# A change to a kernel

A Trainium2 kernel in Tile for eight cores. Each change is traced through the code before it is run; then its result is given, and at the end why.

## The inputs

From the reference program:

~~~python
kernel_name = 'mk_conv_preact_d2_conv_nhwc64_r2_232b6f'
~~~

The reference program's inputs, by name, type and shape, before any split over the cores:

~~~text
x: bfloat16 [8, 128, 128, 32]
L0_conv_w15: bfloat16 [5, 5, 96, 32]
L0_conv_b15: bfloat16 [32]
L0_conv_w25: bfloat16 [5, 5, 32, 32]
L0_conv_b25: bfloat16 [32]
L0_conv_w13: bfloat16 [3, 3, 96, 32]
L0_conv_b13: bfloat16 [32]
L0_conv_w23: bfloat16 [3, 3, 32, 32]
L0_conv_b23: bfloat16 [32]
L0_conv_w12: bfloat16 [2, 2, 96, 32]
L0_conv_b12: bfloat16 [32]
L0_conv_w22: bfloat16 [2, 2, 32, 32]
L0_conv_b22: bfloat16 [32]
L0_conv_wd1: bfloat16 [3, 3, 32, 32]
L0_conv_bd1: bfloat16 [32]
L0_conv_wd2: bfloat16 [3, 3, 32, 32]
L0_conv_bd2: bfloat16 [32]
L0_conv_wd3: bfloat16 [3, 3, 32, 32]
L0_conv_bd3: bfloat16 [32]
L0_conv_wca: bfloat16 [1, 1, 32, 96]
L0_conv_bca: bfloat16 [96]
L0_conv_wcb: bfloat16 [3, 3, 128, 32]
L0_conv_bcb: bfloat16 [32]
L0_conv_bn_gamma: bfloat16 [32]
L0_conv_bn_beta: bfloat16 [32]
L0_conv_bn_mean: bfloat16 [32]
L0_conv_bn_var: bfloat16 [32]
L0_conv_whf: bfloat16 [1, 1, 96, 32]
L0_conv_bhf: bfloat16 [32]
L1_conv_codebook: bfloat16 [512, 32]
~~~

## The kernel

This version passes the check below.

~~~python
import numpy as np
import concourse.bass as bass
import concourse.tile as tile
from concourse import mybir
AF = mybir.ActivationFunctionType
ALU = mybir.AluOpType
AX = mybir.AxisListType
F32 = mybir.dt.float32
F16 = mybir.dt.float16
BF16 = mybir.dt.bfloat16
I32 = mybir.dt.int32
U32 = mybir.dt.uint32
U16 = mybir.dt.uint16
def input_shard_spec():
    return {"x": (("core_a", "core_b", "hbm"), None, None, None)}
LAYOUT16 = {}
LAYOUT32 = {}
def _consts():
    p = np.arange(128)
    c = p % 32
    b = p // 32
    eye32 = (c[:, None] == c[None, :]).astype(np.float32)
    parts16 = []
    def add16(name, a):
        a = np.asarray(a, np.float32).reshape(128, -1)
        off = sum(q.shape[1] for q in parts16)
        LAYOUT16[name] = (off, a.shape[1])
        parts16.append(a)
    vl = np.zeros((128, 64))
    vh = np.zeros((128, 64))
    for h2 in range(64):
        vl[2 * h2, h2] = vl[2 * h2 + 1, h2] = 0.5
        vh[2 * h2, h2], vh[2 * h2 + 1, h2] = -0.5, 0.5
    add16("VL", vl)
    add16("VH", vh)
    add16("ID", np.eye(128))
    sgn = np.array([[1, -1, -1, 1], [1, -1, 1, -1], [1, 1, -1, -1], [1, 1, 1, 1]], np.float32)
    m1 = np.zeros((128, 128))
    for pb in range(4):
        for pos in range(4):
            for ch in range(32):
                m1[32 * pb + ch, 32 * pos + ch] = 0.5 * sgn[pos, pb]
    add16("M1", m1)
    m3 = np.zeros((128, 4, 128))
    for g in range(4):
        for pos in range(4):
            for ch in range(32):
                m3[32 * g + ch, g, 32 * pos + ch] = 0.5
    add16("M3", m3)
    sel = np.zeros((128, 2, 64))
    for pos in range(4):
        i, j = pos // 2, pos % 2
        for ch in range(32):
            sel[32 * pos + ch, i, 32 * j + ch] = 1
    add16("SEL", sel)
    ca = np.zeros((128, 128))
    ca[p % 32 == 0] = 1
    ca[p % 32 == 1] = 4096
    add16("CA", ca)
    add16("CB", np.full((128, 128), 128.0))
    add16("CC", np.full((128, 128), 1.0 / 32.0))
    add16("RB", np.full((128, 512), -3072.0))
    add16("RC", np.tile(np.where(np.arange(512) < 256, np.arange(512) / 512.0, 0.5), (128, 1)))
    k16 = np.concatenate(parts16, 1).astype(np.float16)
    parts32 = []
    def add32(name, a):
        a = np.asarray(a, np.float32).reshape(128, -1)
        off = sum(q.shape[1] for q in parts32)
        LAYOUT32[name] = (off, a.shape[1])
        parts32.append(a)
    add32("A", 0.25 * eye32)
    add32("B", 0.5 * eye32 * (b[:, None] == 0))
    add32("ONES", np.ones((128, 128)))
    add32("NHALF", np.full((128, 128), -0.5))
    add32("eps3", np.full((128, 1), 1e-3))
    add32("pm5", np.full((128, 1), -0.5))
    add32("pp5", np.full((128, 1), 0.5))
    add32("nm2", np.where(b == 0, -2.0, 0.0))
    add32("mhl", np.where(b >= 2, 1.0, 0.0))
    add32("slh", np.where(b < 2, -0.5, 0.5))
    add32("mh", np.where(c == 0, 1.0, 0.0))
    add32("mB", np.where(c == 1, 3072.0, 0.0))
    k32 = np.concatenate(parts32, 1).astype(np.float32)
    return k16, k32
def kernel(tc, ins, outs):
    nc = tc.nc
    PSUM = bass.MemoryType.PSUM
    k16, k32 = _consts()
    d16 = nc.inline_tensor(k16)
    d32 = nc.inline_tensor(k32)
    V, S, G, T = nc.vector, nc.scalar, nc.gpsimd, nc.tensor
    I = {k.replace("L0_conv_", "").replace("L1_conv_", ""): v for k, v in ins.items()}
    mm = T.matmul
    pools = []
    def pool(name, **kw):
        cm = tc.tile_pool(name=name, **kw)
        p = cm.__enter__()
        pools.append(cm)
        return p
    sp = pool("sb", bufs=1)
    dp = pool("db", bufs=2)
    def sb(name, shape, dt):
        return sp.tile(shape, dt, name=name)
    xs = sp.tile([128, 4096], BF16, tag="big0", name="xs")
    xv = I["x"][0].rearrange("h w c -> h (w c)")
    c16 = sb("c16", list(k16.shape), F16)
    c32 = sb("c32", list(k32.shape), F32)
    def K16(n):
        o, l = LAYOUT16[n]
        return c16[:, o:o + l]
    def K32(n):
        o, l = LAYOUT32[n]
        return c32[:, o:o + l]
    TB = {5: 0, 3: 25, 2: 34}
    w1r = sb("w1r", [128, 38, 32], BF16)
    vec = sb("vec", [16, 128], BF16)
    w2 = sb("w2", [128, 38, 32], BF16)
    wd = sb("wd", [128, 27, 32], BF16)
    wca = sb("wca", [128, 128], BF16)
    wcb = sb("wcb", [128, 9, 32], BF16)
    whf = sb("whf", [128, 32], BF16)
    cbn = sb("cbn", [128, 4, 32], BF16)
    V.memset(vec[:], 40.0)
    V.memset(w1r[0:32], 0.0)
    V.memset(wca[:, 0:32], 0.0)
    V.memset(whf[0:32], 0.0)
    nc.sync.dma_start(xs[:, 0:1024], xv[:, 0:1024])
    nc.scalar.dma_start(c16[:, :256], d16[:, :256])
    nc.scalar.dma_start(xs[:, 1024:2048], xv[:, 1024:2048])
    nc.sync.dma_start(xs[:, 2048:3072], xv[:, 2048:3072])
    nc.scalar.dma_start(xs[:, 3072:4096], xv[:, 3072:4096])
    nc.sync.dma_start(c32[:], d32[:])
    for k in (5, 3, 2):
        nc.scalar.dma_start(w1r[32:128, TB[k]:TB[k] + k * k, :], I["w1%d" % k].rearrange("a b i o -> i (a b) o"))
    names = ["b15", "b13", "b12", "b25", "b23", "b22", "bd1", "bd2", "bd3", "bcb", "bn_gamma", "bn_beta", "bn_mean", "bn_var", "bhf"]
    for r, n in enumerate(names):
        nc.sync.dma_start(vec[r:r + 1, :].rearrange("p (q c) -> p q c", q=4), I[n][:].unsqueeze(0).broadcast_to([4, 32]).unsqueeze(0))
    nc.sync.dma_start(vec[15:16, 32:128], I["bca"][:].unsqueeze(0))
    nc.sync.dma_start(cbn[:], I["codebook"].rearrange("(k p) c -> p k c", p=128))
    for k in (5, 3, 2):
        for q in range(4):
            nc.sync.dma_start(w2[32 * q:32 * q + 32, TB[k]:TB[k] + k * k, :], I["w2%d" % k].rearrange("a b i o -> i (a b) o"))
    nc.sync.dma_start(c16[:, 256:], d16[:, 256:])
    for l in range(3):
        for q in range(4):
            nc.sync.dma_start(wd[32 * q:32 * q + 32, 9 * l:9 * l + 9, :], I["wd%d" % (l + 1)].rearrange("a b i o -> i (a b) o"))
    for q in range(4):
        nc.sync.dma_start(wca[32 * q:32 * q + 32, 32:128], I["wca"][0, 0])
    nc.sync.dma_start(wcb[:], I["wcb"].rearrange("a b i o -> i (a b) o"))
    nc.sync.dma_start(whf[32:128], I["whf"][0, 0])
    def border(eng, t, p):
        R, C = t.shape[-2], t.shape[-1]
        eng.memset(t[:, 0:p, :], 0.0)
        eng.memset(t[:, R - p:R, :], 0.0)
        eng.memset(t[:, p:R - p, 0:p], 0.0)
        eng.memset(t[:, p:R - p, C - p:C], 0.0)
    H = sb("H", [128, 68, 68], F16)
    border(G, H, 2)
    Y = {k: sb("Y%d" % k, [128, 20, 68], F16) for k in (5, 3, 2)}
    for k in (5, 3, 2):
        border(G, Y[k], 2)
    D1 = sb("D1", [128, 8, 4, 68], F16)
    D2 = sb("D2", [128, 20, 68], F16)
    D3 = sb("D3", [128, 8, 4, 68], F16)
    border(G, D2, 2)
    for t in (D1, D3):
        G.memset(t[:, 0:2], 0.0)
        G.memset(t[:, 6:8], 0.0)
        G.memset(t[:, :, :, 0:2], 0.0)
        G.memset(t[:, :, :, 66:68], 0.0)
    P = sb("P", [128, 66, 66], F16)
    border(G, P, 1)
    def powr(out, a, e):
        G.tensor_tensor(out, a, K32("pm5" if e < 0 else "pp5"), op=ALU.pow)
    lh = sp.tile([128, 64, 2, 32], F16, tag="big1", name="lh")
    xp = xs[:].rearrange("h (w j c) -> h w j c", j=2, c=32)
    for q in range(4):
        sl = slice(16 * q, 16 * q + 16)
        V.tensor_tensor(lh[:, sl, 0, :], xp[:, sl, 0, :], xp[:, sl, 1, :], op=ALU.add)
        V.tensor_tensor(lh[:, sl, 1, :], xp[:, sl, 1, :], xp[:, sl, 0, :], op=ALU.subtract)
    st = sb("st", [128, 8, 6], F32)
    vt = sb("vt", [128, 16], F32)
    with tc.tile_pool(name="ps1", bufs=1, space=PSUM) as pp:
        for q in range(8):
            ps = pp.tile([128, 512], F32, tag="dw", bufs=5, name="dw")
            for w in range(8):
                w2i = 8 * q + w
                for bd in range(4):
                    mm(ps[32 * bd:32 * bd + 32, 64 * w:64 * w + 64], lh[:, w2i, bd // 2, :], K16("VH" if bd % 2 else "VL"),
                       start=(w == 0), stop=(w == 7), skip_group_check=True)
            S.activation(H[:, 2:66, 2 + 8 * q:10 + 8 * q].rearrange("p h w -> p w h"), ps[:].rearrange("p (w h) -> p w h", w=8), AF.Identity)
            V.bn_stats(st[:, q, :], ps[:])
        mv = sb("mv", [128, 2], F32)
        V.bn_aggr(mv[:], st[:])
        ex = sb("ex", [128, 1], F32)
        V.scalar_tensor_tensor(ex[:], mv[:, 0:1], mv[:, 0:1], mv[:, 1:2], op0=ALU.mult, op1=ALU.add)
        pst = pp.tile([128, 2], F32, tag="sm", bufs=2, name="pst")
        mm(pst[:, 0:1], K32("A"), ex[:], start=True, stop=True, skip_group_check=True)
        mm(pst[:, 1:2], K32("B"), mv[:, 0:1], start=True, stop=True, skip_group_check=True)
        sm = sb("sm", [128, 2], F32)
        V.tensor_copy(sm[:], pst[:])
        vv = sb("vv", [128, 1], F32)
        V.scalar_tensor_tensor(vv[:], sm[:, 1:2], sm[:, 1:2], sm[:, 0:1], op0=ALU.mult, op1=ALU.subtract)
        V.tensor_scalar(vv[:], vv[:], -1.0, 1e-5, op0=ALU.mult, op1=ALU.add)
        rs = sb("rs", [128, 1], F32)
        powr(rs[:], vv[:], -0.5)
        w1 = sb("w1", [128, 38, 32], F16)
        V.tensor_scalar(w1[:, 0:25], w1r[:, 0:25], rs[:], None, op0=ALU.mult)
        V.tensor_scalar(w1[:, 25:38], w1r[:, 25:38], rs[:], None, op0=ALU.mult)
    def lrelu(dst, u):
        V.scalar_tensor_tensor(dst, u, 0.3, u, op0=ALU.mult, op1=ALU.max)
    hs = sb("hs", [128, 1], F32)
    hfn = sp.tile([128, 64, 64], F16, tag="big2", name="hfn")
    dg = sb("dg", [128, 1], F32)
    M1s = sb("M1s", [128, 128], F16)
    M2 = sb("M2", [128, 4, 32], F16)
    bhp = sb("bhp", [128, 1], F32)
    bds = sb("bds", [128, 3], F32)
    sg = sb("sg", [128, 2], F32)
    vb = sb("vb", [128, 1], F32)
    def small():
        V.tensor_scalar(hs[:], sm[:, 1:2], K32("nm2"), rs[:], op0=ALU.mult, op1=ALU.mult)
        G.tensor_scalar(hfn[:], H[:, 2:66, 2:66], rs[:], hs[:], op0=ALU.mult, op1=ALU.add)
        V.tensor_scalar(dg[:], K32("mhl"), rs[:], 1.0, op0=ALU.mult, op1=ALU.add)
        V.tensor_scalar(M1s[:], K16("M1"), dg[:], None, op0=ALU.mult)
        for q in range(4):
            V.tensor_scalar(M2[:, q, :], whf[:], -0.5 if q < 2 else 0.5, None, op0=ALU.mult)
        V.tensor_scalar(bhp[:], vt[:, 14:15], K32("slh"), None, op0=ALU.mult)
        for l, e in enumerate((3, 5, 7)):
            V.tensor_scalar(bds[:, l:l + 1], vt[:, 6 + l:7 + l], 2.0 ** -e, None, op0=ALU.mult)
        V.tensor_tensor(vb[:], vt[:, 13:14], K32("eps3"), op=ALU.add)
        powr(vb[:], vb[:], -0.5)
        V.tensor_tensor(sg[:, 0:1], vb[:], vt[:, 10:11], op=ALU.mult)
        V.tensor_tensor(sg[:, 1:2], vt[:, 9:10], vt[:, 12:13], op=ALU.subtract)
        V.tensor_scalar(sg[:, 1:2], sg[:, 1:2], sg[:, 0:1], vt[:, 11:12], op0=ALU.mult, op1=ALU.add)
    cbT = sb("cbT", [128, 512], F32)
    cbq = sb("cbq", [128, 512], F32)
    tab = sb("tab", [128, 1536, 2], BF16)
    cmx = sb("cmx", [128, 2], F32)
    cm = sb("cm", [128, 1], F32)
    def codebook(pp):
        cbr = sb("cbr", [128, 4, 4, 32], BF16)
        for q in range(4):
            V.tensor_copy(cbr[:, :, q, :], cbn[:])
        cbe = sb("cbe", [128, 4, 2, 8, 16], BF16)
        for q in range(8):
            G.tensor_copy(cbe[:, :, :, q, :], cbn[:].rearrange("p k (q e) -> p k e q", e=2))
        zc = pp.tile([128, 4, 512], F32, tag="z", bufs=1, name="zc")
        pc = zc[:, 0]
        for k in range(4):
            mm(pc[:, 128 * k:128 * k + 128], cbr[:, k].rearrange("p q c -> p (q c)"), K16("ID"), start=(k == 0), stop=(k == 3), skip_group_check=True)
        V.tensor_copy(cbT[:], pc)
        V.tensor_tensor(cbq[:], cbT[:], cbT[:], op=ALU.mult)
        V.tensor_tensor(cbT[:, 256:], cbT[:, 256:], cbT[:, :256], op=ALU.subtract)
        G.memset(tab[:, 0:512], 0.0)
        G.memset(tab[:, 1024:1536], 0.0)
        for e in range(2):
            pt = zc[:, 1 + e]
            for k in range(4):
                mm(pt[:, 128 * k:128 * k + 128], cbe[:, k, e].rearrange("p q c -> p (q c)"), K16("ID"), start=(k == 0), stop=(k == 3), skip_group_check=True)
            S.activation(tab[:, 512:1024, e], pt, AF.Identity)
        pn = zc[:, 3]
        mm(pn, K32("NHALF")[0:32, :], cbq[0:32, :], start=True, stop=True)
        V.tensor_reduce(cmx[:, 0:1], pn, axis=AX.X, op=ALU.min)
        V.tensor_scalar(cmx[:, 0:1], cmx[:, 0:1], -1.0, 1e-30, op0=ALU.mult, op1=ALU.add)
        V.tensor_scalar(cmx[:, 1:2], cmx[:, 0:1], 2.0, None, op0=ALU.mult)
        powr(cm[:], cmx[:, 1:2], 0.5)
        V.tensor_tensor(cbq[:, 256:], cbq[:, 256:], cbq[:, :256], op=ALU.subtract)
    xf = sp.tile([128, 4, 64, 16], F16, tag="big0", name="xf")
    xg = sp.tile([128, 64, 64], F16, tag="big1", name="xg")
    st2 = sb("st2", [128, 8, 6], F32)
    am16 = sb("am16", [128, 512], F16)
    with tc.tile_pool(name="ps2", bufs=1, space=PSUM, reuse_waits="tile") as pp:
        for bi, k in enumerate((5, 3, 2)):
            ps = pp.tile([128, 2, 512], F32, tag="c1", bufs=2, name="c1")
            o = {5: 2, 3: 1, 2: 0}[k]
            for h in range(2):
                for t in range(k * k):
                    dy, dx = t // k - o, t % k - o
                    for g in range(4):
                        r0 = 2 + 16 * g + 8 * h + dy
                        mm(ps[32 * g:32 * g + 32, h, :], w1[:, TB[k] + t, :], H[:, r0:r0 + 8, 2 + dx:66 + dx],
                           start=(t == 0), stop=(t == k * k - 1), skip_group_check=True)
                if bi == 0 and h == 0:
                    pv = pp.tile([128, 4, 512], F32, tag="z", bufs=1, name="pv")[:, 0, 0:16]
                    mm(pv, vec[:], K16("ID")[0:16, 0:16], start=True, stop=True)
                    V.tensor_copy(vt[:], pv)
                u = dp.tile([128, 512], F16, tag="u1", name="u1")
                S.activation(u[:], ps[:, h, :], AF.Identity, bias=vt[:, bi:bi + 1])
                lrelu(Y[k][:, 2 + 8 * h:10 + 8 * h, 2:66], u[:].rearrange("p (a b) -> p a b", a=8))
            if bi == 0:
                small()
                codebook(pp)
            yk = Y[k]
            for g in range(4):
                if g > 0 and k != 2:
                    G.tensor_copy(yk[32 * g:32 * g + 32, 0:2, 2:66], yk[32 * g - 32:32 * g, 16:18, 2:66])
                if g < 3:
                    G.tensor_copy(yk[32 * g:32 * g + 32, 18:20, 2:66], yk[32 * g + 32:32 * g + 64, 2:4, 2:66])
        acc = sb("acc", [128, 4, 4, 64], F16)
        for bi, k in enumerate((5, 3, 2)):
            pz = pp.tile([128, 4, 512], F32, tag="z", bufs=1, name="z")
            o = {5: 2, 3: 1, 2: 0}[k]
            for t in range(k * k):
                dy, dx = t // k - o, t % k - o
                for c in range(4):
                    for g in range(4):
                        r0 = 2 + 4 * c + dy
                        mm(pz[32 * c:32 * c + 32, g, 0:256], w2[32 * g:32 * g + 32, TB[k] + t, :],
                           Y[k][32 * g:32 * g + 32, r0:r0 + 4, 2 + dx:66 + dx],
                           start=(t == 0), stop=(t == k * k - 1), skip_group_check=True)
            u = dp.tile([128, 4, 4, 64], F16, tag="u2", name="u2")
            S.activation(u[:].rearrange("p a g b -> p g a b"), pz[:, :, 0:256].rearrange("p g (a b) -> p g a b", a=4), AF.Identity, bias=vt[:, 3 + bi:4 + bi])
            if bi == 0:
                lrelu(acc[:], u[:])
            else:
                v = dp.tile([128, 4, 4, 64], F16, tag="v2", name="v2")
                lrelu(v[:], u[:])
                if bi == 1:
                    V.tensor_tensor(acc[:], acc[:], v[:], op=ALU.add)
                else:
                    V.tensor_tensor(D1[:, 2:6, :, 2:66].rearrange("p a g b -> p (a g) b"), acc[:].rearrange("p a g b -> p (a g) b"), v[:].rearrange("p a g b -> p (a g) b"), op=ALU.add)
        def halo_q(D):
            for c in range(4):
                e0, e1 = (V, G)[c % 2], (G, V)[c % 2]
                if c > 0:
                    e0.tensor_copy(D[32 * c:32 * c + 32, 0:2, :, 2:66].rearrange("p a g b -> p (a g) b"), D[32 * c - 32:32 * c, 4:6, :, 2:66].rearrange("p a g b -> p (a g) b"))
                else:
                    e0.tensor_copy(D[0:32, 0:2, 1:4, 2:66], D[96:128, 4:6, 0:3, 2:66])
                if c < 3:
                    e1.tensor_copy(D[32 * c:32 * c + 32, 6:8, :, 2:66].rearrange("p a g b -> p (a g) b"), D[32 * c + 32:32 * c + 64, 2:4, :, 2:66].rearrange("p a g b -> p (a g) b"))
                else:
                    e1.tensor_copy(D[96:128, 6:8, 0:3, 2:66], D[0:32, 2:4, 1:4, 2:66])
        def halo_g(D):
            for g in range(4):
                if g > 0:
                    V.tensor_copy(D[32 * g:32 * g + 32, 0:2, 2:66], D[32 * g - 32:32 * g, 16:18, 2:66])
                if g < 3:
                    G.tensor_copy(D[32 * g:32 * g + 32, 18:20, 2:66], D[32 * g + 32:32 * g + 64, 2:4, 2:66])
        def dil(l, src, quarter):
            pz = pp.tile([128, 4, 512], F32, tag="z", bufs=1, name="z")
            for t in range(9):
                dy, dx = 2 * (t // 3 - 1), 2 * (t % 3 - 1)
                for a in range(4):
                    for b in range(4):
                        if quarter:
                            rhs = src[32 * b:32 * b + 32, 2 + dy:6 + dy, a, 2 + dx:66 + dx]
                        else:
                            rhs = src[32 * b:32 * b + 32, 2 + 4 * a + dy:6 + 4 * a + dy, 2 + dx:66 + dx]
                        mm(pz[32 * a:32 * a + 32, b, 0:256], wd[32 * b:32 * b + 32, 9 * l + t, :], rhs,
                           start=(t == 0), stop=(t == 8), skip_group_check=True)
            sc = (2.0 ** -3, 2.0 ** -2, 2.0 ** -2)[l]
            if quarter:
                u = dp.tile([128, 4, 256], F16, tag="u3", name="u3")
                S.activation(u[:], pz[:, :, 0:256], AF.Identity, bias=bds[:, l:l + 1], scale=sc)
            else:
                u = dp.tile([128, 4, 4, 64], F16, tag="u2", name="u2")
                S.activation(u[:].rearrange("p a g b -> p g a b"), pz[:, :, 0:256].rearrange("p g (a b) -> p g a b", a=4), AF.Identity, bias=bds[:, l:l + 1], scale=sc)
            return u
        halo_q(D1)
        u = dil(0, D1, True)
        lrelu(D2[:, 2:18, 2:66], u[:].rearrange("p g (a b) -> p (g a) b", a=4))
        halo_g(D2)
        u = dil(1, D2, False)
        lrelu(D3[:, 2:6, :, 2:66].rearrange("p a g b -> p (a g) b"), u[:].rearrange("p a g b -> p (a g) b"))
        halo_q(D3)
        u = dil(2, D3, True)
        d3 = sb("d3", [128, 1024], F16)
        lrelu(d3[:], u[:].rearrange("p g n -> p (g n)"))
        S.preload_act_table(AF.Sigmoid)
        for h in range(2):
            pz = pp.tile([128, 4, 512], F32, tag="z", bufs=1, name="z")
            for g in range(4):
                mm(pz[:, g, :], wca[32 * g:32 * g + 32, :], d3[32 * g:32 * g + 32, 512 * h:512 * h + 512], start=True, stop=True)
            al = dp.tile([128, 4, 512], F16, tag="al", name="al")
            for g2 in range(2):
                S.activation(al[:, 2 * g2:2 * g2 + 2], pz[:, 2 * g2:2 * g2 + 2, :], AF.Sigmoid, bias=vt[:, 15:16], scale=2.0 ** 7)
            for g in range(4):
                r0 = 16 * g + 8 * h
                V.tensor_tensor(P[:, 1 + r0:9 + r0, 1:65], al[:, g].rearrange("p (a b) -> p a b", a=8), hfn[:, r0:r0 + 8, :], op=ALU.mult)
        S.preload_act_table(AF.Silu)
        pc = pp.tile([128, 2, 512], F32, tag="c1", bufs=2, name="c1")
        pL = sb("pL", [128, 1024], F16)
        for h in range(2):
            for t in range(9):
                dy, dx = t // 3 - 1, t % 3 - 1
                for g in range(4):
                    r0 = 1 + 16 * g + 8 * h + dy
                    mm(pc[32 * g:32 * g + 32, h, :], wcb[:, t, :], P[:, r0:r0 + 8, 1 + dx:65 + dx],
                       start=(t == 0), stop=(t == 8), skip_group_check=True)
            S.activation(pL[:, 512 * h:512 * h + 512], pc[:, h, :], AF.Silu, bias=sg[:, 1:2], scale=sg[:, 0:1])
        m3 = K16("M3").rearrange("p (g n) -> p g n", g=4)
        for h in range(2):
            for g in range(4):
                r0 = 16 * g + 8 * h
                ps = pp.tile([128, 512], F32, tag="c1", bufs=2, name="x1")
                mm(ps[:], M1s[:], H[:, 2 + r0:10 + r0, 2:66], start=True, stop=False)
                mm(ps[:], M2[:].rearrange("p q c -> p (q c)"), P[:, 1 + r0:9 + r0, 1:65], start=False, stop=False)
                mm(ps[:], m3[:, g, :], pL[:, 512 * h:512 * h + 512], start=False, stop=True)
                S.activation(xf[:, g, :, 8 * h:8 * h + 8].rearrange("p w h -> p h w"), ps[:].rearrange("p (h w) -> p h w", h=8), AF.Identity, bias=bhp[:])
                q = 4 * h + g
                V.bn_stats(st2[:, q, :], xf[:, g, :, 8 * h:8 * h + 8])
                ch = xf[:, g, :, 8 * h:8 * h + 8]
                if q == 0:
                    S.activation(am16[:], ps[:], AF.Abs, bias=bhp[:])
                else:
                    xa = dp.tile([128, 512], F16, tag="xa", name="xa")
                    S.activation(xa[:], ps[:], AF.Abs, bias=bhp[:])
                    V.tensor_tensor(am16[:], am16[:], xa[:], op=ALU.max)
                G.tensor_copy(xg[:, :, r0:r0 + 8], ch)
    with tc.tile_pool(name="ps3", bufs=1, space=PSUM, reuse_waits="tile") as pp:
        mv2 = sb("mv2", [128, 3], F32)
        V.bn_aggr(mv2[:, 0:2], st2[:])
        V.scalar_tensor_tensor(mv2[:, 1:2], mv2[:, 0:1], mv2[:, 0:1], mv2[:, 1:2], op0=ALU.mult, op1=ALU.add)
        pst = pp.tile([128, 2, 512], F32, tag="sc", bufs=4, name="pst2")[:, 0, 0:2]
        mm(pst, K32("A"), mv2[:, 0:2], start=True, stop=True)
        V.tensor_reduce(mv2[:, 2:3], am16[:], axis=AX.X, op=ALU.max)
        s2 = sb("s2", [128, 2], F32)
        V.tensor_copy(s2[:], pst)
        v2 = sb("v2s", [128, 1], F32)
        V.scalar_tensor_tensor(v2[:], s2[:, 0:1], s2[:, 0:1], s2[:, 1:2], op0=ALU.mult, op1=ALU.subtract)
        V.tensor_scalar(v2[:], v2[:], -1.0, 1e-5, op0=ALU.mult, op1=ALU.add)
        rs2 = sb("rs2", [128, 1], F32)
        powr(rs2[:], v2[:], -0.5)
        nm = sb("nm", [128, 1], F32)
        V.tensor_scalar(nm[:], s2[:, 0:1], -1.0, None, op0=ALU.mult)
        ab = sb("ab", [128, 2], F32)
        V.scalar_tensor_tensor(ab[:, 0:1], nm[:], s2[:, 0:1], mv2[:, 2:3], op0=ALU.max, op1=ALU.add)
        V.tensor_scalar(ab[:, 0:1], ab[:, 0:1], rs2[:], None, op0=ALU.mult)
        V.tensor_tensor(ab[:, 1:2], ab[:, 0:1], ab[:, 0:1], op=ALU.mult)
        pr = pp.tile([128, 2, 512], F32, tag="sc", bufs=4, name="pr")[:, 0, 0:1]
        mm(pr, K32("ONES"), ab[:, 1:2], start=True, stop=True)
        r2 = sb("r2", [128, 1], F32)
        V.tensor_copy(r2[:], pr)
        powr(r2[:], r2[:], 0.5)
        sc = sb("sc", [128, 1], F32)
        V.tensor_scalar(sc[:], r2[:], cm[:], cmx[:, 0:1], op0=ALU.mult, op1=ALU.add)
        V.reciprocal(sc[:], sc[:])
        V.tensor_scalar(sc[:], sc[:], 32000.0, None, op0=ALU.mult)
        nv = sb("nv", [128, 1], F32)
        V.tensor_scalar(nv[:], nm[:], rs2[:], None, op0=ALU.mult)
        L1 = sb("L1", [32, 128], F32)
        V.tensor_scalar(L1[:], K32("ONES")[0:32, :], nv[0:32], None, op0=ALU.mult)
        pb = pp.tile([128, 2, 512], F32, tag="sc", bufs=4, name="pb")[:, 0]
        mm(pb, K32("NHALF")[0:32, :], cbq[0:32, :], start=True, stop=False)
        mm(pb, L1[:], cbT[0:32, :], start=False, stop=True)
        mhs = sb("mhs", [128, 1], F32)
        V.tensor_tensor(mhs[:], K32("mh"), sc[:], op=ALU.mult)
        rA = sb("rA", [128, 512], F16)
        V.tensor_scalar(rA[:], pb, mhs[:], K32("mB"), op0=ALU.mult, op1=ALU.add)
        rc = sb("rc", [128, 1], F32)
        V.tensor_tensor(rc[:], rs2[:], sc[:], op=ALU.mult)
        cbs = sb("cbs", [128, 512], F16)
        V.tensor_scalar(cbs[:], cbT[:], rc[:], None, op0=ALU.mult)
        ident = K16("ID")
        sel = K16("SEL").rearrange("p (i n) -> p i n", i=2)
        ixs = [sb("ix%d" % i, [128, 17], U16) for i in range(2)]
        for t in ixs:
            V.memset(t[:], 512)
        evs = [sp.tile([128, 8, 512], BF16, tag="big2" if w == 7 else "ev%d" % w, name="ev%d" % w) for w in range(8)]
        obs = [sb("ob%d" % w, [128, 512], BF16) for w in range(8)]
        ov = outs[0].rearrange("r (h i) w c -> i h r (w c)", i=2)
        gts = {}
        tasks = [(W, s4, i) for W in range(8) for s4 in range(4) for i in range(2)]
        slot, keys = {}, {}
        def steps(n, step):
            W, s4, i = tasks[n]
            for j in range(2):
                q = 64 * i + 32 * j
                out = slot[n][:, j, :]
                if step == 0:
                    mm(out, xf[q:q + 32, s4, 8 * W:8 * W + 8, :].rearrange("p w h -> p (w h)"), cbs[q:q + 32, :], start=True, stop=False)
                elif step == 1:
                    mm(out, K16("CA")[q:q + 32, :], rA[q:q + 32, :], start=False, stop=False)
                elif step == 2:
                    mm(out, K16("CB")[q:q + 32, :], K16("RB")[q:q + 32, :], start=False, stop=False)
                else:
                    mm(out, K16("CC")[q:q + 32, :], K16("RC")[q:q + 32, :], start=False, stop=True)
        def fold(n):
            W, s4, i = tasks[n]
            rl = dp.tile([128, 2, 256], F32, tag="rl", bufs=3, name="rl")
            S.activation(rl[:], slot[n][:, :, 256:512], AF.Relu)
            for j in range(2):
                kc = 8 * j + 4 * i + s4
                V.tensor_tensor_reduce(dp.tile([128, 256], BF16, tag="junk", bufs=6, name="junk")[:], slot[n][:, j, 0:256], rl[:, j], 1.0, -1e9, ALU.add, ALU.max, keys[W][:, kc:kc + 1])
        def gather(W, key):
            ki = dp.tile([128, 16], I32, tag="ki", name="ki")
            V.tensor_scalar(ki[:], key[:], 512.0, None, op0=ALU.mult)
            ix = ixs[W % 2]
            V.tensor_scalar(ix[:, 0:16], ki[:].bitcast(U16).rearrange("p (n e) -> p n e", e=2)[:, :, 0], 511, 512, op0=ALU.bitwise_and, op1=ALU.bitwise_or)
            gt = dp.tile([128, 257], U32, tag="gt", name="gt")
            G.indirect_copy(gt[:], tab[:].rearrange("p n e -> p (n e)").bitcast(U32), ix[:], i_know_this_is_slow=True)
            gts[W] = gt
        def emit(W, cc):
            po = pp.tile([128, 2, 512], F32, tag="sc", bufs=4, name="po")[:, 0]
            for g in range(8):
                for i in range(2):
                    mm(po[64 * i:64 * i + 64, 64 * g:64 * g + 64], xg[:, 8 * W + g, :], sel[:, i, :],
                       start=(g == 0), stop=False, skip_group_check=True)
            gb = gts[W][:].bitcast(BF16)[:, 0:512].rearrange("p (j n e) -> p j n e", j=2, e=2)
            pov = po.rearrange("p (g j q e) -> p j e g q", g=8, j=2, e=2)
            for j in range(2):
                for e in range(2):
                    mm(pov[:, j, e], gb[:, j, :, e], ident, start=False, stop=(j == 1 and e == 1), skip_group_check=True)
            S.activation(obs[W][:], po, AF.Identity)
            cc.remote_dma_broadcast_einops(evs[W][:], obs[W][:], remote_sem=cc.sems[W], repeat="R p f -> S p R f")
        def store(W, cc):
            cc.wait_inc(cc.sems[W], 16, acquire=[evs[W][:]])
            for i in range(2):
                nc.sync.dma_start(ov[i][:, :, 512 * W:512 * W + 512], evs[W][64 * i:64 * i + 64])
        with tc.collective(replica_groups=[list(range(8))], shared_outs=[e[:] for e in evs], sems=8) as cc:
            for n in range(len(tasks) + 1):
                if n < len(tasks):
                    W = tasks[n][0]
                    if n % 8 == 0:
                        keys[W] = dp.tile([128, 16], F32, tag="key", name="key")
                    slot[n] = pp.tile([128, 2, 512], F32, tag="sc", bufs=4, name="sc")
                for a in range(2):
                    if n > 0:
                        steps(n - 1, 2 + a)
                    if n < len(tasks):
                        steps(n, a)
                if n > 0:
                    fold(n - 1)
                    W = tasks[n - 1][0]
                    if n % 8 == 0:
                        gather(W, keys[W])
                        if W > 1:
                            store(W - 2, cc)
                    if n % 8 == 5 and W > 0:
                        emit(W - 1, cc)
            emit(7, cc)
            store(6, cc)
            store(7, cc)
    for cm_ in reversed(pools):
        cm_.__exit__(None, None, None)
~~~

## The check

Each version is built for the chip and then run in the instruction-level simulator with its race detector on. The run must end, and the outputs must be finite and agree with the reference within bounds. A version can fail by a data race, a semaphore race, a deadlock, NaN or inf, wrong values, a read of memory that it has not written, or a refusal by the build. The simulator fills memory that was never written with NaN and refuses most reads of bytes that still belong to an earlier tile. Tile gives a tile its slot at its first write; tiles of one tag take their slots in the order in which the code first writes them, while other ready work may be reordered; a deadlock over slots is found when the kernel is built. The race detector takes semaphore waits and drains, with what follows from them, as order. Queue order serves between TensorE's matmuls and transposes, except in the row-tile case below; on another engine it does not order a compute instruction's write after an earlier compute instruction's read, whatever the distance. It also counts as data races, when nothing orders them, two engines on one PSUM bank and 32-partition quadrant, reads included; two matmuls from different row tiles of one tiling mode into one bank and quadrant; and two Pool instructions in which different Q7 cores both read or both write the same 16 partitions, the cores being counted from each operand's start partition. A wait on an engine's compute instruction covers its earlier compute instructions. Most reads of SBUF or PSUM bytes last written under another tensor's name are refused, padding included.

## Change 1, to the kernel above

~~~diff
--- before.py
+++ after.py
@@ -130,24 +130,24 @@
     nc.sync.dma_start(xs[:, 2048:3072], xv[:, 2048:3072])
     nc.scalar.dma_start(xs[:, 3072:4096], xv[:, 3072:4096])
     nc.sync.dma_start(c32[:], d32[:])
-    for k in (5, 3, 2):
-        nc.scalar.dma_start(w1r[32:128, TB[k]:TB[k] + k * k, :], I["w1%d" % k].rearrange("a b i o -> i (a b) o"))
+    for k in (2, 3, 5):
+        nc.sync.dma_start(w1r[32:128, TB[k]:TB[k] + k * k, :], I["w1%d" % k].rearrange("a b i o -> i (a b) o"))
+    nc.sync.dma_start(cbn[:], I["codebook"].rearrange("(k p) c -> p k c", p=128))
     names = ["b15", "b13", "b12", "b25", "b23", "b22", "bd1", "bd2", "bd3", "bcb", "bn_gamma", "bn_beta", "bn_mean", "bn_var", "bhf"]
     for r, n in enumerate(names):
-        nc.sync.dma_start(vec[r:r + 1, :].rearrange("p (q c) -> p q c", q=4), I[n][:].unsqueeze(0).broadcast_to([4, 32]).unsqueeze(0))
-    nc.sync.dma_start(vec[15:16, 32:128], I["bca"][:].unsqueeze(0))
-    nc.sync.dma_start(cbn[:], I["codebook"].rearrange("(k p) c -> p k c", p=128))
-    for k in (5, 3, 2):
+        (nc.sync, G)[r % 2].dma_start(vec[r:r + 1, :].rearrange("p (q c) -> p q c", q=4), I[n][:].unsqueeze(0).broadcast_to([4, 32]).unsqueeze(0))
+    G.dma_start(vec[15:16, 32:128], I["bca"][:].unsqueeze(0))
+    for k in (2, 3, 5):
         for q in range(4):
             nc.sync.dma_start(w2[32 * q:32 * q + 32, TB[k]:TB[k] + k * k, :], I["w2%d" % k].rearrange("a b i o -> i (a b) o"))
     nc.sync.dma_start(c16[:, 256:], d16[:, 256:])
+    nc.sync.dma_start(whf[32:128], I["whf"][0, 0])
     for l in range(3):
         for q in range(4):
             nc.sync.dma_start(wd[32 * q:32 * q + 32, 9 * l:9 * l + 9, :], I["wd%d" % (l + 1)].rearrange("a b i o -> i (a b) o"))
     for q in range(4):
         nc.sync.dma_start(wca[32 * q:32 * q + 32, 32:128], I["wca"][0, 0])
     nc.sync.dma_start(wcb[:], I["wcb"].rearrange("a b i o -> i (a b) o"))
-    nc.sync.dma_start(whf[32:128], I["whf"][0, 0])
     def border(eng, t, p):
         R, C = t.shape[-2], t.shape[-1]
         eng.memset(t[:, 0:p, :], 0.0)
@@ -155,19 +155,18 @@
         eng.memset(t[:, p:R - p, 0:p], 0.0)
         eng.memset(t[:, p:R - p, C - p:C], 0.0)
     H = sb("H", [128, 68, 68], F16)
-    border(G, H, 2)
+    border(V, H, 2)
     Y = {k: sb("Y%d" % k, [128, 20, 68], F16) for k in (5, 3, 2)}
-    for k in (5, 3, 2):
-        border(G, Y[k], 2)
-    D1 = sb("D1", [128, 8, 4, 68], F16)
-    D2 = sb("D2", [128, 20, 68], F16)
-    D3 = sb("D3", [128, 8, 4, 68], F16)
-    border(G, D2, 2)
-    for t in (D1, D3):
-        G.memset(t[:, 0:2], 0.0)
-        G.memset(t[:, 6:8], 0.0)
-        G.memset(t[:, :, :, 0:2], 0.0)
-        G.memset(t[:, :, :, 66:68], 0.0)
+    for k in (2, 3, 5):
+        border(V if k < 5 else G, Y[k], 2)
+    Dg = sb("Dg", [128, 20, 68], F16)
+    border(G, Dg, 2)
+    Ds = [sb("Ds%d" % i, [128, 2, 12, 68], F16) for i in range(3)]
+    for t in Ds:
+        G.memset(t[:, :, 0:2], 0.0)
+        G.memset(t[:, :, 10:12], 0.0)
+        G.memset(t[:, :, 2:10, 0:2], 0.0)
+        G.memset(t[:, :, 2:10, 66:68], 0.0)
     P = sb("P", [128, 66, 66], F16)
     border(G, P, 1)
     def powr(out, a, e):
@@ -238,15 +237,14 @@
     tab = sb("tab", [128, 1536, 2], BF16)
     cmx = sb("cmx", [128, 2], F32)
     cm = sb("cm", [128, 1], F32)
-    def codebook(pp):
+    def codebook(zb):
         cbr = sb("cbr", [128, 4, 4, 32], BF16)
         for q in range(4):
             V.tensor_copy(cbr[:, :, q, :], cbn[:])
         cbe = sb("cbe", [128, 4, 2, 8, 16], BF16)
         for q in range(8):
             G.tensor_copy(cbe[:, :, :, q, :], cbn[:].rearrange("p k (q e) -> p k e q", e=2))
-        zc = pp.tile([128, 4, 512], F32, tag="z", bufs=1, name="zc")
-        pc = zc[:, 0]
+        pc = zb[:, 2]
         for k in range(4):
             mm(pc[:, 128 * k:128 * k + 128], cbr[:, k].rearrange("p q c -> p (q c)"), K16("ID"), start=(k == 0), stop=(k == 3), skip_group_check=True)
         V.tensor_copy(cbT[:], pc)
@@ -255,11 +253,11 @@
         G.memset(tab[:, 0:512], 0.0)
         G.memset(tab[:, 1024:1536], 0.0)
         for e in range(2):
-            pt = zc[:, 1 + e]
+            pt = zb[:, 3 - e]
             for k in range(4):
                 mm(pt[:, 128 * k:128 * k + 128], cbe[:, k, e].rearrange("p q c -> p (q c)"), K16("ID"), start=(k == 0), stop=(k == 3), skip_group_check=True)
             S.activation(tab[:, 512:1024, e], pt, AF.Identity)
-        pn = zc[:, 3]
+        pn = zb[:, 3]
         mm(pn, K32("NHALF")[0:32, :], cbq[0:32, :], start=True, stop=True)
         V.tensor_reduce(cmx[:, 0:1], pn, axis=AX.X, op=ALU.min)
         V.tensor_scalar(cmx[:, 0:1], cmx[:, 0:1], -1.0, 1e-30, op0=ALU.mult, op1=ALU.add)
@@ -271,8 +269,31 @@
     st2 = sb("st2", [128, 8, 6], F32)
     am16 = sb("am16", [128, 512], F16)
     with tc.tile_pool(name="ps2", bufs=1, space=PSUM, reuse_waits="tile") as pp:
-        for bi, k in enumerate((5, 3, 2)):
-            ps = pp.tile([128, 2, 512], F32, tag="c1", bufs=2, name="c1")
+        def ztile():
+            return pp.tile([128, 4, 512], F32, tag="z", bufs=2, name="z")
+        def halo_g(D, up=True):
+            for g in range(4):
+                if g > 0 and up:
+                    V.tensor_copy(D[32 * g:32 * g + 32, 0:2, 2:66], D[32 * g - 32:32 * g, 16:18, 2:66])
+                if g < 3:
+                    G.tensor_copy(D[32 * g:32 * g + 32, 18:20, 2:66], D[32 * g + 32:32 * g + 64, 2:4, 2:66])
+        def halo_s(D):
+            def qd(c):
+                return D[32 * c:32 * c + 32]
+            for a in (0, 2):
+                V.tensor_copy(qd(a + 1)[:, :, 0:2, 2:66], qd(a)[:, :, 8:10, 2:66])
+                V.tensor_copy(qd(a)[:, :, 10:12, 2:66], qd(a + 1)[:, :, 2:4, 2:66])
+                G.tensor_copy(qd(a)[:, 1, 0:2, 2:66], qd(a + 1)[:, 0, 8:10, 2:66])
+                G.tensor_copy(qd(a + 1)[:, 0, 10:12, 2:66], qd(a)[:, 1, 2:4, 2:66])
+            V.tensor_copy(qd(2)[:, 0, 0:2, 2:66], qd(1)[:, 1, 8:10, 2:66])
+            V.tensor_copy(qd(1)[:, 1, 10:12, 2:66], qd(2)[:, 0, 2:4, 2:66])
+        def evac(pz, bias, scale):
+            u = dp.tile([128, 2, 512], F16, tag="u2", name="u2")
+            for p, b in ((0, 0), (1, 0), (0, 1)):
+                S.activation(u[64 * p:64 * p + 64, b], pz[64 * p:64 * p + 64, 2 * p + b], AF.Identity, bias=bias[64 * p:64 * p + 64], scale=scale)
+            V.tensor_scalar(u[64:128, 1], pz[64:128, 3], scale, bias[64:128], op0=ALU.mult, op1=ALU.add)
+            return u
+        def conv1(k, bi, ps, extra=None):
             o = {5: 2, 3: 1, 2: 0}[k]
             for h in range(2):
                 for t in range(k * k):
@@ -281,95 +302,105 @@
                         r0 = 2 + 16 * g + 8 * h + dy
                         mm(ps[32 * g:32 * g + 32, h, :], w1[:, TB[k] + t, :], H[:, r0:r0 + 8, 2 + dx:66 + dx],
                            start=(t == 0), stop=(t == k * k - 1), skip_group_check=True)
-                if bi == 0 and h == 0:
-                    pv = pp.tile([128, 4, 512], F32, tag="z", bufs=1, name="pv")[:, 0, 0:16]
-                    mm(pv, vec[:], K16("ID")[0:16, 0:16], start=True, stop=True)
-                    V.tensor_copy(vt[:], pv)
+            if extra:
+                extra()
+            for h in range(2):
                 u = dp.tile([128, 512], F16, tag="u1", name="u1")
                 S.activation(u[:], ps[:, h, :], AF.Identity, bias=vt[:, bi:bi + 1])
                 lrelu(Y[k][:, 2 + 8 * h:10 + 8 * h, 2:66], u[:].rearrange("p (a b) -> p a b", a=8))
-            if bi == 0:
-                small()
-                codebook(pp)
-            yk = Y[k]
-            for g in range(4):
-                if g > 0 and k != 2:
-                    G.tensor_copy(yk[32 * g:32 * g + 32, 0:2, 2:66], yk[32 * g - 32:32 * g, 16:18, 2:66])
-                if g < 3:
-                    G.tensor_copy(yk[32 * g:32 * g + 32, 18:20, 2:66], yk[32 * g + 32:32 * g + 64, 2:4, 2:66])
-        acc = sb("acc", [128, 4, 4, 64], F16)
-        for bi, k in enumerate((5, 3, 2)):
-            pz = pp.tile([128, 4, 512], F32, tag="z", bufs=1, name="z")
+            halo_g(Y[k], up=k != 2)
+        za, zb = ztile(), ztile()
+        def pvec():
+            pv = zb[:, 2, 0:16]
+            mm(pv, vec[:], K16("ID")[0:16, 0:16], start=True, stop=True)
+            V.tensor_copy(vt[:], pv)
+            small()
+        conv1(2, 2, za[:, 0:2], pvec)
+        conv1(3, 1, za[:, 2:4])
+        codebook(zb)
+        conv1(5, 0, zb[:, 0:2])
+        def conv2(k):
+            pz = ztile()
             o = {5: 2, 3: 1, 2: 0}[k]
             for t in range(k * k):
                 dy, dx = t // k - o, t % k - o
-                for c in range(4):
+                for h in range(2):
                     for g in range(4):
-                        r0 = 2 + 4 * c + dy
-                        mm(pz[32 * c:32 * c + 32, g, 0:256], w2[32 * g:32 * g + 32, TB[k] + t, :],
-                           Y[k][32 * g:32 * g + 32, r0:r0 + 4, 2 + dx:66 + dx],
+                        c = 2 * (g // 2) + h
+                        r0 = 2 + 8 * h + dy
+                        mm(pz[32 * c:32 * c + 32, g, :], w2[32 * g:32 * g + 32, TB[k] + t, :],
+                           Y[k][32 * g:32 * g + 32, r0:r0 + 8, 2 + dx:66 + dx],
                            start=(t == 0), stop=(t == k * k - 1), skip_group_check=True)
-            u = dp.tile([128, 4, 4, 64], F16, tag="u2", name="u2")
-            S.activation(u[:].rearrange("p a g b -> p g a b"), pz[:, :, 0:256].rearrange("p g (a b) -> p g a b", a=4), AF.Identity, bias=vt[:, 3 + bi:4 + bi])
-            if bi == 0:
-                lrelu(acc[:], u[:])
-            else:
-                v = dp.tile([128, 4, 4, 64], F16, tag="v2", name="v2")
-                lrelu(v[:], u[:])
-                if bi == 1:
-                    V.tensor_tensor(acc[:], acc[:], v[:], op=ALU.add)
+            return evac(pz, vt[:, {5: 3, 3: 4, 2: 5}[k]:{5: 4, 3: 5, 2: 6}[k]], 1.0)
+        def strips(D, s):
+            return D[:, s, 2:10, 2:66]
+        def r8(ap):
+            return ap.rearrange("p (a b) -> p a b", a=8)
+        u = conv2(2)
+        v2 = sb("v2", [128, 2, 512], F16)
+        for b in range(2):
+            lrelu(v2[:, b], u[:, b])
+        u = conv2(3)
+        for b in range(2):
+            v3 = dp.tile([128, 512], F16, tag="v3", name="v3")
+            lrelu(v3[:], u[:, b])
+            V.tensor_tensor(strips(Ds[0], b), r8(v3[:]), r8(v2[:, b]), op=ALU.add)
+        halo_s(Ds[0])
+        u = conv2(5)
+        for b in range(2):
+            lrelu(strips(Ds[1], b), r8(u[:, b]))
+        halo_s(Ds[1])
+        def tap(l, pz, D, strip, h, t, start, stop):
+            dy, dx = 2 * (t // 3 - 1), 2 * (t % 3 - 1)
+            for c in range(4):
+                if strip:
+                    g = 2 * (c // 2) + h
+                    rhs = D[32 * c:32 * c + 32, h, 2 + dy:10 + dy, 2 + dx:66 + dx]
                 else:
-                    V.tensor_tensor(D1[:, 2:6, :, 2:66].rearrange("p a g b -> p (a g) b"), acc[:].rearrange("p a g b -> p (a g) b"), v[:].rearrange("p a g b -> p (a g) b"), op=ALU.add)
-        def halo_q(D):
-            for c in range(4):
-                e0, e1 = (V, G)[c % 2], (G, V)[c % 2]
-                if c > 0:
-                    e0.tensor_copy(D[32 * c:32 * c + 32, 0:2, :, 2:66].rearrange("p a g b -> p (a g) b"), D[32 * c - 32:32 * c, 4:6, :, 2:66].rearrange("p a g b -> p (a g) b"))
-                else:
-                    e0.tensor_copy(D[0:32, 0:2, 1:4, 2:66], D[96:128, 4:6, 0:3, 2:66])
-                if c < 3:
-                    e1.tensor_copy(D[32 * c:32 * c + 32, 6:8, :, 2:66].rearrange("p a g b -> p (a g) b"), D[32 * c + 32:32 * c + 64, 2:4, :, 2:66].rearrange("p a g b -> p (a g) b"))
-                else:
-                    e1.tensor_copy(D[96:128, 6:8, 0:3, 2:66], D[0:32, 2:4, 1:4, 2:66])
-        def halo_g(D):
-            for g in range(4):
-                if g > 0:
-                    V.tensor_copy(D[32 * g:32 * g + 32, 0:2, 2:66], D[32 * g - 32:32 * g, 16:18, 2:66])
-                if g < 3:
-                    G.tensor_copy(D[32 * g:32 * g + 32, 18:20, 2:66], D[32 * g + 32:32 * g + 64, 2:4, 2:66])
-        def dil(l, src, quarter):
-            pz = pp.tile([128, 4, 512], F32, tag="z", bufs=1, name="z")
-            for t in range(9):
-                dy, dx = 2 * (t // 3 - 1), 2 * (t % 3 - 1)
-                for a in range(4):
-                    for b in range(4):
-                        if quarter:
-                            rhs = src[32 * b:32 * b + 32, 2 + dy:6 + dy, a, 2 + dx:66 + dx]
-                        else:
-                            rhs = src[32 * b:32 * b + 32, 2 + 4 * a + dy:6 + 4 * a + dy, 2 + dx:66 + dx]
-                        mm(pz[32 * a:32 * a + 32, b, 0:256], wd[32 * b:32 * b + 32, 9 * l + t, :], rhs,
-                           start=(t == 0), stop=(t == 8), skip_group_check=True)
-            sc = (2.0 ** -3, 2.0 ** -2, 2.0 ** -2)[l]
-            if quarter:
-                u = dp.tile([128, 4, 256], F16, tag="u3", name="u3")
-                S.activation(u[:], pz[:, :, 0:256], AF.Identity, bias=bds[:, l:l + 1], scale=sc)
-            else:
-                u = dp.tile([128, 4, 4, 64], F16, tag="u2", name="u2")
-                S.activation(u[:].rearrange("p a g b -> p g a b"), pz[:, :, 0:256].rearrange("p g (a b) -> p g a b", a=4), AF.Identity, bias=bds[:, l:l + 1], scale=sc)
-            return u
-        halo_q(D1)
-        u = dil(0, D1, True)
-        lrelu(D2[:, 2:18, 2:66], u[:].rearrange("p g (a b) -> p (g a) b", a=4))
-        halo_g(D2)
-        u = dil(1, D2, False)
-        lrelu(D3[:, 2:6, :, 2:66].rearrange("p a g b -> p (a g) b"), u[:].rearrange("p a g b -> p (a g) b"))
-        halo_q(D3)
-        u = dil(2, D3, True)
+                    g = 2 * (c // 2) + h
+                    rhs = D[32 * c:32 * c + 32, 2 + 8 * h + dy:10 + 8 * h + dy, 2 + dx:66 + dx]
+                mm(pz[32 * g:32 * g + 32, c, :], wd[32 * c:32 * c + 32, 9 * l + t, :], rhs, start=start, stop=stop, skip_group_check=True)
+        UP, MID, DN = (0, 1, 2), (3, 4, 5), (6, 7, 8)
+        pz = ztile()
+        for t in range(9):
+            for h in range(2):
+                tap(0, pz, Ds[0], True, h, t, t == 0, False)
+        for h in range(2):
+            for t in MID:
+                tap(0, pz, Ds[1], True, h, t, False, False)
+        for t in UP + DN:
+            for h in range(2):
+                tap(0, pz, Ds[1], True, h, t, False, t == 8)
+        u = evac(pz, bds[:, 0:1], 2.0 ** -3)
+        for b in range(2):
+            lrelu(Dg[:, 2 + 8 * b:10 + 8 * b, 2:66], r8(u[:, b]))
+        halo_g(Dg)
+        pz = ztile()
+        for t in MID:
+            tap(1, pz, Dg, False, 0, t, t == 3, False)
+        for a, b in ((MID, DN), (UP, UP), (DN, ())):
+            for i in range(3):
+                tap(1, pz, Dg, False, 1, a[i], a[i] == 3, a[i] == 8)
+                if b:
+                    tap(1, pz, Dg, False, 0, b[i], False, b[i] == 2)
+        u = evac(pz, bds[:, 1:2], 2.0 ** -2)
+        for b in range(2):
+            lrelu(strips(Ds[2], b), r8(u[:, b]))
+        halo_s(Ds[2])
+        pz = ztile()
+        for h in range(2):
+            for t in MID:
+                tap(2, pz, Ds[2], True, h, t, t == 3, False)
+        for t in UP + DN:
+            for h in range(2):
+                tap(2, pz, Ds[2], True, h, t, False, t == 8)
+        u = evac(pz, bds[:, 2:3], 2.0 ** -2)
         d3 = sb("d3", [128, 1024], F16)
-        lrelu(d3[:], u[:].rearrange("p g n -> p (g n)"))
+        for b in range(2):
+            lrelu(d3[:, 512 * b:512 * b + 512], u[:, b])
         S.preload_act_table(AF.Sigmoid)
         for h in range(2):
-            pz = pp.tile([128, 4, 512], F32, tag="z", bufs=1, name="z")
+            pz = ztile()
             for g in range(4):
                 mm(pz[:, g, :], wca[32 * g:32 * g + 32, :], d3[32 * g:32 * g + 32, 512 * h:512 * h + 512], start=True, stop=True)
             al = dp.tile([128, 4, 512], F16, tag="al", name="al")
@@ -379,33 +410,36 @@
                 r0 = 16 * g + 8 * h
                 V.tensor_tensor(P[:, 1 + r0:9 + r0, 1:65], al[:, g].rearrange("p (a b) -> p a b", a=8), hfn[:, r0:r0 + 8, :], op=ALU.mult)
         S.preload_act_table(AF.Silu)
-        pc = pp.tile([128, 2, 512], F32, tag="c1", bufs=2, name="c1")
+        pc = ztile()
         pL = sb("pL", [128, 1024], F16)
         for h in range(2):
-            for t in range(9):
+            for t in MID + UP + DN:
                 dy, dx = t // 3 - 1, t % 3 - 1
                 for g in range(4):
                     r0 = 1 + 16 * g + 8 * h + dy
                     mm(pc[32 * g:32 * g + 32, h, :], wcb[:, t, :], P[:, r0:r0 + 8, 1 + dx:65 + dx],
-                       start=(t == 0), stop=(t == 8), skip_group_check=True)
+                       start=(t == 3), stop=(t == 8), skip_group_check=True)
             S.activation(pL[:, 512 * h:512 * h + 512], pc[:, h, :], AF.Silu, bias=sg[:, 1:2], scale=sg[:, 0:1])
         m3 = K16("M3").rearrange("p (g n) -> p g n", g=4)
         for h in range(2):
+            px = ztile()
             for g in range(4):
                 r0 = 16 * g + 8 * h
-                ps = pp.tile([128, 512], F32, tag="c1", bufs=2, name="x1")
-                mm(ps[:], M1s[:], H[:, 2 + r0:10 + r0, 2:66], start=True, stop=False)
-                mm(ps[:], M2[:].rearrange("p q c -> p (q c)"), P[:, 1 + r0:9 + r0, 1:65], start=False, stop=False)
-                mm(ps[:], m3[:, g, :], pL[:, 512 * h:512 * h + 512], start=False, stop=True)
-                S.activation(xf[:, g, :, 8 * h:8 * h + 8].rearrange("p w h -> p h w"), ps[:].rearrange("p (h w) -> p h w", h=8), AF.Identity, bias=bhp[:])
+                mm(px[:, g], M1s[:], H[:, 2 + r0:10 + r0, 2:66], start=True, stop=False)
+                mm(px[:, g], M2[:].rearrange("p q c -> p (q c)"), P[:, 1 + r0:9 + r0, 1:65], start=False, stop=False)
+            for g in range(4):
+                r0 = 16 * g + 8 * h
+                ps = px[:, g]
+                mm(ps, m3[:, g, :], pL[:, 512 * h:512 * h + 512], start=False, stop=True)
+                S.activation(xf[:, g, :, 8 * h:8 * h + 8].rearrange("p w h -> p h w"), ps.rearrange("p (h w) -> p h w", h=8), AF.Identity, bias=bhp[:])
                 q = 4 * h + g
                 V.bn_stats(st2[:, q, :], xf[:, g, :, 8 * h:8 * h + 8])
                 ch = xf[:, g, :, 8 * h:8 * h + 8]
                 if q == 0:
-                    S.activation(am16[:], ps[:], AF.Abs, bias=bhp[:])
+                    S.activation(am16[:], ps, AF.Abs, bias=bhp[:])
                 else:
                     xa = dp.tile([128, 512], F16, tag="xa", name="xa")
-                    S.activation(xa[:], ps[:], AF.Abs, bias=bhp[:])
+                    S.activation(xa[:], ps, AF.Abs, bias=bhp[:])
                     V.tensor_tensor(am16[:], am16[:], xa[:], op=ALU.max)
                 G.tensor_copy(xg[:, :, r0:r0 + 8], ch)
     with tc.tile_pool(name="ps3", bufs=1, space=PSUM, reuse_waits="tile") as pp:
~~~

### Trace

1. The hunks, in order.
 - DMA hunk: `w1r` moves to `nc.sync` in order 2, 3, 5. `cbn` and `whf` load earlier. Odd rows of `vec` and row 15 are issued from `G`.
 - Border hunk: `H`, `Y[2]` and `Y[3]` are bordered by `V`. D1/D2/D3 become `Dg` [128,20,68] and three `Ds` [128,2,12,68].
 - Codebook hunks: `pc`, `pt` and `pn` use banks 2 and 3 of a passed tile `zb`.
 - ps2 hunk: one tag "z" with bufs=2 and 4 banks each. New helpers are `halo_s`, `evac`, `conv1`, `conv2` and `tap`. The k order is 2, 3, 5, and `acc`, `v2` in `dp`, `u3`, `halo_q` and `dil` go.
 - Tail hunk: `pc` and `px` use "z", and taps run MID, UP, DN.

2. DMA hunk. `V.memset(vec[:], 40.0)` precedes all row loads. r = 0..14 loads rows 0..14 (seven on `G`), and row 15 columns 32:128 also go through `G`. Does the issuing engine matter? The copies neither cast nor transpose, and SWDGE accepts plain copies. The `pv` matmul reads all 16 rows, every byte written by memset or DMA, so it sees no NaN. ID sits at columns 128..255 of `c16` (64+64 before it), inside the first `:256` load. The three `w1r` ranges are 34:38, 25:34 and 0:25, whole as before.

3. Space. Gone: `acc` 2048, D1 and D3 4352 each, D2 2720, `v2` 4096, `u3` 4096, in all 21664 B per partition. New: `Dg` 2720, `Ds` 3 x 3264 = 9792, `v2` 2048, `v3` 2 x 1024, in all 16608 B. SBUF use shrinks. PSUM: 2 x 4 banks = 8, exactly all, with ps1 closed first. It fits.

4. Slots of "z". `za, zb = ztile(), ztile()`. First writes: `za` by the k=2 matmuls, `zb` by `pvec`'s `mm(pv, ...)` as `extra()`. The third tile, `conv2(2)`, needs `za` freed; its last readers are the `S.activation` pair of `conv1(3, 1, za[:, 2:4])`, written earlier in the code. The fourth, `conv2(3)`, needs `zb`: last read by codebook and the `conv1(5)` evacuation, both earlier. In the tail the sequence is sigmoid h=0, h=1, `pc`, `px0`, `px1`. While `px0` is open `pc` is still read by Silu: two live, two slots. `px1` takes `pc`'s slot after the Silu reads, which depend on nothing in `px1`. No cycle.

5. Banks 2 and 3 of `zb`. `pv` (bank 2) is read by `V.tensor_copy(vt[:], pv)`. `pc` (bank 2) is read by V. `pt` with e=0 is bank 3, e=1 is bank 2, both read by S. `pn` is bank 3, read by V. Could a TensorE write overtake a read? These are accesses within one tensor, and same-bank pairs of two engines are serialized by the framework. `conv1(5)` uses banks 0 and 1 only. `pv` (K=16) and `pc` (K=128) are also separated through V's read, so row tiles do not meet.

6. conv2 by hand. `c = 2 * (g // 2) + h`. g=0,h=0: quadrant 0, bank 0. g=1,h=1: quadrant 1, bank 1. g=3,h=1: quadrant 3, bank 3. Row tile g always hits bank g, so two row tiles never share a bank. `start` at t=0 comes once per (g,h), and h selects a different quadrant; the Trainium skill (PSUM) says a first matmul clears its bank on only the quadrants it writes, so h=1 does not clear h=0. N = 8 x 64 = 512, one bank. Rows: for k=5, r0 runs 0..12 and ends at 20, inside 20.

7. evac. Written: banks 0,1 on partitions 0:64, banks 2,3 on 64:128. Reads: (p,b)=(0,0) bank 0 low, (1,0) bank 2 high, (0,1) bank 1 low, and V bank 3 high. Is any unwritten half read? No: the four reads match the four written halves. S and V use different banks, so no collision arises. `V.tensor_scalar` has one PSUM tensor and an fp32 pointer at start 64, with output to SBUF, which is legal. scale then bias matches `scale*in + bias`. The bias columns are 3, 4, 5 for k=5, 3, 2, and conv1 uses 0, 1, 2: both as before.

8. Layout of strips. Quadrant c=2p+h, slot b comes from group g=2p+b, half h: image row 32p+16b+8h. The vertical order is (a,0), (a+1,0), (a,1), (a+1,1).
 - `qd(a + 1)[:, :, 0:2]` from `qd(a)[:, :, 8:10]`: the preceding strip, right for both slots, and its reverse too.
 - `qd(a)[:, 1, 0:2]` from `qd(a + 1)[:, 0, 8:10]`: right, and its reverse.
 - (2,0) from (1,1) and back: right.
 Top of (0,0) and bottom of (3,1) stay at the memset zero. Pad columns of rows 2:10 and full rows 0:2, 10:12 are memset, so no unwritten bytes are read.

9. tap, strip form. Source c, slot h, goes to quadrant g=2(c//2)+h, bank c. Example c=1,h=1: rows 16+8=24, output quadrant 1, bank 1. evac gives u quadrant 1, b=1: row 16*1+8*1=24. Consistent with `Dg[:, 2 + 8 * b:...]` and with `d3`. Non-strip form, c=3,h=0: rows 48..55, output quadrant 2, bank 3, and u quadrant 2, b=1: row 32+16=48, the strip layout for `Ds[2]`. rhs rows for a strip: dy=-2 gives 0:8, dy=2 gives 4:12, within 12. Row tile c meets only bank c.

10. Tap counts and flags. l=0: nine taps of `Ds[0]` with start at t=0; then `Ds[1]` MID and UP+DN, nine more, stop at 8. Is the sum right? `Ds[0]` holds lrelu3+lrelu2, `Ds[1]` lrelu5, and the convolution is linear. Their Y pads: `halo_g(Y[k], up=k != 2)`; k=2 has dy in 0..1 and needs no upper halo. l=1: h=0 runs MID, DN, UP; h=1 runs MID, UP, DN, each with start only at t=3, first in its bank and quadrant. l=2: start at t=3 for each h. `wcb`: start t=3, stop t=8, all nine.

11. Pool copies. `halo_s` on G writes quadrants 0..3 starting at their own first partitions, and each source read also starts at its quadrant's start, so the same Q7 core serves the same 16 partitions in these copies. Earlier full-height memsets are served by other cores: is the overlap of rows 0:2 and 10:12 ordered? It is a write after write on one tile, tracked by overlap, and the framework orders these Pool writes with a semaphore wait. V copies write other (quadrant, slot) regions than G's. V memsets on H touch only borders; S fills the interior.

12. px tail. For each g, M1s starts bank g and M2 adds; after the four, m3 adds and stops. Each group has its own bank, so no start clears another. S and Abs read `ps` of bank g after m3; bank g+1 is independent. `M1s`, `M2`, `bhp` are written by `small()`, called from `pvec` after `vt` is written and before use. `v2` (name "v2") and the later "v2s" do not clash.

13. Weighing. No shape, bank, halo or count came out wrong. The riskiest new access is `evac` reading half-banks beside a V read; it closes with `c = 2 * (g // 2) + h` matching `pz[64 * p:64 * p + 64, 2 * p + b]`. Residual risk is the ordering of Pool copies after full-height memsets, and rounding shifts in the nearest-code choice, though the new sum rounds once less. The forecast is that the version passes.

Verdict before the run: it passes the check (chance of passing: 84 in 100).

### Result

The version passed the check.

## Why change 1 passed

A near version read memory that it had not written, or went out of bounds:

~~~text
concourse.bass_interp.WorkerFailure: Worker process crashed during simulation: 1 (exit code 1), 2 (exit code 1), 3 (exit code 1), 4 (exit code 1), 5 (exit code 1), 6 (exit code 1), 7 (exit code 1), 8 (exit code 1)
Worker 1 raised RuntimeError: Attempt to read data for sbuf tensor vt_229 (id: 28) accessed memory that's uninitialized
(The other workers' errors are in this exception's `raised`, and on stderr.)
~~~

From that version to this one:

~~~diff
--- before.py
+++ after.py
@@ -311,5 +311,4 @@
             halo_g(Y[k], up=k != 2)
         za, zb = ztile(), ztile()
-        conv1(2, 2, za[:, 0:2])
         def pvec():
             pv = zb[:, 2, 0:16]
@@ -317,5 +316,6 @@
             V.tensor_copy(vt[:], pv)
             small()
-        conv1(3, 1, za[:, 2:4], pvec)
+        conv1(2, 2, za[:, 0:2], pvec)
+        conv1(3, 1, za[:, 2:4])
         codebook(zb)
         conv1(5, 0, zb[:, 0:2])
~~~

The easiest thing to get wrong was where `vt` is filled. Every `conv1` evacuation reads it as a bias: `S.activation(u[:], ps[:, h, :], AF.Identity, bias=vt[:, bi:bi + 1])`. Its only writer is `V.tensor_copy(vt[:], pv)` in `pvec`, which also calls `small()`.

In this version `conv1(2, 2, za[:, 0:2], pvec)` passes it to the first `conv1`. There `if extra:` / `extra()` stands after the k=2 matmuls and before the evacuation loop, so the write precedes the first read in program order and Tile adds the wait.

The near version called `conv1(2, 2, za[:, 0:2])` first and without it, giving `pvec` to `conv1(3, 1, za[:, 2:4], pvec)`. The k=2 evacuation then read `vt[:, 2:3]` with no earlier writer, which is the message's uninitialized read of `vt_229`. Those lines are all that differs. The rule comes from the check and the message: a tile's bytes must be written before an activation reads them as its bias.

The strip layout also holds: `c = 2 * (g // 2) + h` writes exactly the half-banks that the four reads of `evac` take, and each row tile keeps its own bank.

On a chip. No chip run of this version is shown, and a pass in the simulator leaves that open.

The trace in hindsight. The forecast was right. One sentence of step 11 is false: V and G copies in `halo_s` do share (quadrant, slot) regions, as when V writes `qd(a)[:, :, 10:12, 2:66]` and G writes `qd(a)[:, 1, 0:2, 2:66]`. What keeps those writes apart is their rows, 10:12 against 0:2, so they still do not overlap. Steps 6 to 10 carried it: half-banks, strip order and start flags all recount correctly, as do the totals 21664 B and 16608 B in step 3. The near version's fault was the order of `vt` against its first bias read. Step 4 places `pvec` as `extra()` and step 12 puts `small()` after `vt`, but neither tests the k=2 evacuation against that write. Step 11 rests on the framework's waits for overlapping Pool writes rather than on a printed wait; the pass settles that doubt, and the rounding doubt of step 13, for the simulator only.

To carry over. When a change reorders phases around a tile that is filled once and then used as a bias, find its only write and confirm that it stands in program order before the first evacuation that reads it.
